# A change to a kernel

A Trainium2 kernel in raw Bass. Each change is traced through the code before it is run; then its result is given, and at the end why.

## The inputs

The reference program's inputs, by name, type and shape:

~~~text
x: float32 [2, 1024, 256]
cond_1024: float32 [2, 256]
mask_BxS_bf1: bool [2, 1024]
L0_cond_norm_g: float32 [256]
L0_cond_norm_b: float32 [256]
L0_cond_Wq: float32 [256, 256]
L0_cond_bq: float32 [256]
L0_cond_Wk: float32 [256, 256]
L0_cond_bk: float32 [256]
L0_cond_Wv: float32 [256, 256]
L0_cond_bv: float32 [256]
L0_cond_emb_W: float32 [256, 512]
L0_cond_emb_b: float32 [512]
L0_cond_sn_g: float32 [256]
L0_cond_sn_b: float32 [256]
L0_cond_out_W: float32 [256, 256]
L0_cond_out_b: float32 [256]
L1_cond_ln_g: float32 [256]
L1_cond_ln_b: float32 [256]
L1_cond_Wg: float32 [256, 256]
L1_cond_bg: float32 [256]
L1_cond_Wb: float32 [256, 256]
L1_cond_bb: float32 [256]
L1_cond_Wqkv: float32 [768, 256]
L1_cond_bqkv: float32 [768]
L1_cond_Wp: float32 [256, 256]
L1_cond_bp: float32 [256]
L1_cond_W1: float32 [1024, 256]
L1_cond_b1: float32 [1024]
L1_cond_W2: float32 [256, 1024]
L1_cond_b2: float32 [256]
L2_cond_norm1_w: float32 [256]
L2_cond_film1_w: float32 [256, 512]
L2_cond_film1_b: float32 [512]
L2_cond_q_w: float32 [256, 256]
L2_cond_q_b: float32 [256]
L2_cond_k_w: float32 [256, 256]
L2_cond_k_b: float32 [256]
L2_cond_v_w: float32 [256, 256]
L2_cond_v_b: float32 [256]
L2_cond_proj_w: float32 [256, 256]
L2_cond_proj_b: float32 [256]
L2_cond_norm2_w: float32 [256]
L2_cond_film2_w: float32 [256, 512]
L2_cond_film2_b: float32 [512]
L2_cond_mlp_w1: float32 [256, 1024]
L2_cond_mlp_b1: float32 [1024]
L2_cond_mlp_w2: float32 [1024, 256]
L2_cond_mlp_b2: float32 [256]
L3_cond_wq: float32 [256, 256]
L3_cond_bq: float32 [256]
L3_cond_wk: float32 [256, 256]
L3_cond_bk: float32 [256]
L3_cond_wv: float32 [256, 256]
L3_cond_bv: float32 [256]
L3_cond_wo: float32 [256, 256]
L3_cond_bo: float32 [256]
L3_cond_ln1_g: float32 [256]
L3_cond_ln1_b: float32 [256]
L3_cond_ada1_w: float32 [256, 512]
L3_cond_ada1_b: float32 [512]
L3_cond_ln2_g: float32 [256]
L3_cond_ln2_b: float32 [256]
L3_cond_ada2_w: float32 [256, 512]
L3_cond_ada2_b: float32 [512]
L3_cond_ff_w1: float32 [256, 1024]
L3_cond_ff_b1: float32 [1024]
L3_cond_ff_w2: float32 [1024, 256]
L3_cond_ff_b2: float32 [256]
~~~

## The kernel

This version passes the check below. Parts that the changes do not touch are left out, as marked.

~~~python
from contextlib import ExitStack
import numpy as np
import concourse.bass as bass
from concourse import mybir
F32 = mybir.dt.float32
BF16 = mybir.dt.bfloat16
U8 = mybir.dt.uint8
ACT = mybir.ActivationFunctionType
ALU = mybir.AluOpType
AX = mybir.AxisListType
P = 128
B = 2
T = 1024
D = 256
H = 16
HD = D // H
NH = B * H
CC = D // P
NT = B * T // P
TT = T // P
CW = 512
NC = B * T // CW
CT = CW // P
CPB = T // CW
FF = 4 * D
FC = FF // P
PARTS = 3
Q_PARTS = (0, 0, 0, 1, 1, 2)
K_PARTS = (0, 1, 2, 0, 1, 0)
ROW_MASK = HD * len(Q_PARTS)
ROW_MAX = ROW_MASK + 1
MAX_ROWS = ROW_MASK + 1
EXP_ROWS = ROW_MASK + 3
LDS = 4
SITES = ("l0_out", "l1", "l3_attn", "l3_mlp", "l2_attn", "l2_mlp")
AB = {n: i for i, n in enumerate(SITES)}
AB["l0_in"] = len(SITES)
NS = len(SITES)
# ... lines 39 to 50 left out
ROWS = ["bq0", "bv0", "ob0", "gate0", "gate1", "bv1", "bp1", "bg1", "bb1", "lng1", "lnb1",
# ... lines 52 to 54 left out
def build(nc, ins, out):
    ctx = ExitStack()
    with ctx:
        def sb(name, shape, dt=F32):
            return ctx.enter_context(nc.sbuf_tensor(name, shape, dt))
# ... lines 60 to 63 left out
        S = Sems()
# ... lines 65 to 67 left out
        HEADED = ("l1", "l3")
        NQK = 2 * CC * NC
        TURNED = tuple(n for n in NORMS if n != "l1_post")
        COUNTS = {
            "xh": (NORMS, NC), "transposed": (TURNED, 2 * NC), "h": (TURNED, 2 * NC),
            "pre": (ADDS, NC), "out": (ADDS, 2 * NC), "x": (ADDS, 2 * NC),
            "hid": (("l2", "l3"), FC * NC), "gelu": (("l2", "l3"), FC * NC),
# ... lines 75 to 82 stand in the diff
        for n in ("out_used", "max_turned", "max_split", "max_copied", "max_min", "max_hi"):
            COUNTS[n] = (HEADED, NH)
# ... lines 85 to 92 left out
        def at(name, stage, value):
            stages, per_stage = COUNTS[name]
            return S[name], value + stages.index(stage) * per_stage
        X = sb("X", [P, NT, D])
        hT = sb("hT", [P, CC, B * T])
        xh = sb("xh", [P, 2, CT, D])
        arena = sb("arena", [P, 4 * NT * D])
        aux = sb("aux", [P, NT * D])
# ... lines 101 to 104 left out
        wM = sb("wM", [P, 8, CC * D])
        cols = sb("cols", [P, NCOL])
        rows = sb("rows", [P, len(ROWS), D])
# ... lines 108 to 114 left out
        ab = sb("ab", [P, NS + 1, 2, CC, B])
        abrow = sb("abrow", [P, B, 2, D])
# ... lines 117 to 129 left out
        Vc = sb("Vc", [P, 2, 2 * HD, TT])
        OE = sb("OE", [P, 2, 256])
# ... lines 132 to 138 stand in the diff
        maskb = arena[:, 3 * Q4 + 2304:3 * Q4 + 2816].bitcast(BF16)
        kTs = arena[:, 0:Q4].rearrange("p (m t) -> p m t", m=CC)
        q_sb = arena[:, Q4:2 * Q4].rearrange("p (n d) -> p n d", d=D)
# ... lines 142 to 150 left out
        QS = arena[:, 0:Q4 // 2].bitcast(BF16).rearrange("p (s t) -> p s t", s=LDS)
        KS = arena[:, Q4 // 2:Q4].bitcast(BF16).rearrange("p (s t) -> p s t", s=LDS)
        PT = arena[:, Q4:2 * Q4].rearrange("p (s t) -> p s t", s=4)
# ... lines 154 to 160 stand in the diff
        PT4 = arena[:, 3 * Q4:].rearrange("p (k q) -> p k q", k=TT)
        P2 = work[:, :, :].rearrange("p (s h) t -> p s (h t)", s=2)
        G = arena[:, 0:2 * FC * CW].rearrange("p (s f t) -> p s f t", s=2, f=FC)
        wM1 = wM[:, 0:4, :].rearrange("p a b -> p (a b)").rearrange("p (k n) -> p k n", k=CC)
        wM2 = wM[:, 4:8, :].rearrange("p a b -> p (a b)").rearrange("p (f d) -> p f d", f=FC)
        PQK = nc.dram_tensor("pqk", (2, NH, HD, PARTS, T), BF16, kind="Internal").ap()
        OD = nc.dram_tensor("od", (NH, 2 * HD, T), F32, kind="Internal").ap()
        RD = nc.dram_tensor("rd", (NH, T), F32, kind="Internal").ap()
        MD = nc.dram_tensor("md", (NH, T), BF16, kind="Internal").ap()
        PS = ctx.enter_context(nc.psum_tensor("PS", [P, 8, CW], F32))
        def bank(i):
            return PS[:, i, :]
# ... lines 173 to 176 left out
        ready = {
            "l0_in": lambda e, c: e.wait_ge(S[f"x_{c}"], 16),
            "l0_out": lambda e, c: e.wait_ge(S["l0_y"], 2 * c + 2),
            "l1": lambda e, c: e.wait_ge(*at("x", "l0", 2 * c + 2)),
            "l1_post": lambda e, c: e.wait_ge(*at("x", "l1a", 2 * c + 2)),
            "l2_attn": lambda e, c: e.wait_ge(S["x_l1"], c + 1),
            "l2_mlp": lambda e, c: e.wait_ge(*at("x", "l2a", 2 * c + 2)),
# ... lines 184 to 188 left out
        def norm_stats(dve, site, src, c):
            ready[site](dve, c)
            for k in range(CT):
                n = CT * c + k
                nc.vector.bn_stats(stats[:, n, :], src[:, n, :]).then_inc(S["stats"], 1)
            done = NT * ORDER.index(site) + CT * (c + 1)
            dve.wait_ge(S["stats"], done)
            for k in range(CT):
                n = CT * c + k
                last = nc.vector.bn_aggr(mv[:, n, :], stats[:, n, :])
            last.then_inc(S["moments"], 1)
            if site in RMS:
                sl = slice(CT * c, CT * c + CT)
                dve.wait_ge(S["moments"], NC * ORDER.index(site) + c + 1)
                nc.vector.tensor_tensor(ve[:, sl], mv[:, sl, 0], mv[:, sl, 0], ALU.mult).then_inc(S["msq"], 1)
                r = 2 * (NC * (site == "l2_mlp") + c)
                dve.wait_ge(S["msq"], r + 1)
                nc.vector.tensor_tensor(mv[:, sl, 1], mv[:, sl, 1], ve[:, sl], ALU.add).then_inc(S["msq"], 1)
        def norm_rstd(pool, site, c):
            k = NC * ORDER.index(site) + c
            sl = slice(CT * c, CT * c + CT)
            if site in RMS:
                pool.wait_ge(S["msq"], 2 * (NC * (site == "l2_mlp") + c) + 2)
# ... lines 212 to 217 left out
        def norm_apply(dve, site, src, c):
            i = NC * ORDER.index(site) + c
            dve.wait_ge(S["rstd"], i + 1)
            if site == "l1_post" and c >= 2:
                dve.wait_ge(S["x_l1"], c - 1)
            elif c >= 2:
                dve.wait_ge(*at("transposed", site, 2 * (c - 1)))
            for k in range(CT):
                n = CT * c + k
                if site in RMS:
                    last = nc.vector.tensor_scalar(xh[:, c % 2, k, :], src[:, n, :], rstd[:, n:n + 1],
                                                   None, ALU.mult)
                else:
# ... lines 231 to 236 stand in the diff
                if c:
                    pe.wait_ge(*at("h", site, 2 * (c - 1) + m + 1))
# ... lines 239 to 242 left out
        def norm_modulate(act, site, c, func=ACT.Identity):
            b = c // CPB
            i = AB[site]
            for m in range(CC):
                act.wait_ge(*at("transposed", site, 2 * c + m + 1))
                nc.scalar.activation(hT[:, m, c * CW:(c + 1) * CW], bank(m), func,
                                     bias=ab[:, i, 1, m, b:b + 1],
                                     scale=ab[:, i, 0, m, b:b + 1]).then_inc(S["h"], 1)
# ... lines 251 to 254 left out
        def add_rows(pool, site, name, row):
            for c in range(NC):
                pool.wait_ge(*at("xh", site, c + 1))
# ... lines 258 to 261 left out
        def add_to_x(dve, name, c, b0):
            dve.wait_ge(*at("pre", name, c + 1))
            for p in range(2):
                n = CT * c + 2 * p
                dve.wait_ge(*at("out", name, 2 * c + p + 1))
                nc.vector.tensor_tensor(X[:, n:n + 2, :], banks2t(b0 + p), X[:, n:n + 2, :],
                                        ALU.add).then_inc(S["x"], 1)
        def project_tiles(pe, name, c, b0, lhs, w, wait_bank=True):
            nk = len(w)
            for p in range(2):
                if c and wait_bank:
                    pe.wait_ge(*at("x", name, 2 * (c - 1) + p + 1))
                for q in range(2):
                    for k in range(nk):
                        last = nc.tensor.matmul(PS[:, b0 + p, q * D:(q + 1) * D], lhs(k, 2 * p + q), w[k],
# ... lines 277 to 297 stand in the diff
            act.dma_start(ident[:, :], ins["ident"]).then_inc(S["small"], 16)
# ... lines 299 to 317 stand in the diff
            nc.vector.memset(mhalf[:, :], -0.5)
            nc.vector.memset(zeros8[:, :], 0.0)
# ... lines 320 to 322 left out
            nc.vector.tensor_copy(condBC, condT[:, :, :, None].to_broadcast([P, CC, B, P])).then_inc(S["cond_bc"], 1)
# ... lines 324 to 326 left out
        def dve_cond2(dve):
            dve.wait_ge(S["mask_u8"], 32)
            for q in (0, 32):
                nc.vector.tensor_scalar(maskf[q:q + 1, :], masku[q:q + 1, :], 1.0, 3e38, ALU.subtract,
                                        ALU.mult).then_inc(S["mask_f32"], 1)
            dve.wait_ge(S["mask_f32"], 2)
            for q in (0, 32):
                last = nc.vector.tensor_scalar(maskb[q:q + 1, :], maskf[q:q + 1, :], 10.0, None, ALU.mult)
            last.then_inc(S["mask_bias"], 1)
            dve.wait_ge(S["cond_cols"], 1)
            nc.vector.tensor_tensor(mods[:, :, :], PS[:, 5, 0:4 * NS * B].rearrange("p (i b) -> p i b", b=B),
                                    cols[:, 0:4 * NS, None].to_broadcast([P, 4 * NS, B]), ALU.add).then_inc(S["mod"], 1)
            dve.wait_ge(S["mod"], 1)
            m4 = mods[:, :, :].rearrange("p (s h c) b -> p s h c b", s=NS, h=2)
            nc.vector.tensor_scalar(modg[:, :], m4[:, :, 0], 1.0, None, ALU.add).then_inc(S["mod"], 1)
            dve.wait_ge(S["mod"], 2)
            nc.vector.tensor_copy(modg[:, 1], m4[:, 1, 0]).then_inc(S["mod"], 1)
            dve.wait_ge(S["mod"], 3)
            g = cols[:, COL_G:COL_G + 2 * NS].rearrange("p (s c) -> p s c", s=NS)
            bb = cols[:, COL_B:COL_B + 2 * NS].rearrange("p (s c) -> p s c", s=NS)
            for b in range(B):
                nc.vector.tensor_tensor(ab[:, 0:NS, 0, :, b], modg[:, :, :, b], g, ALU.mult)
                nc.vector.tensor_tensor(ab[:, 0:4, 1, :, b], modg[:, 0:4, :, b], bb[:, 0:4], ALU.mult).then_inc(S["mod"], 1)
            dve.wait_ge(S["mod"], 5)
            for b in range(B):
                nc.vector.tensor_tensor(ab[:, 0:4, 1, :, b], ab[:, 0:4, 1, :, b], m4[:, 0:4, 1, :, b], ALU.add)
                last = nc.vector.tensor_copy(ab[:, 4:6, 1, :, b], m4[:, 4:6, 1, :, b])
            last.then_inc(S["ab"], 1)
            dve.wait_ge(S["cond_rows"], 1)
            dve.wait_ge(S["rows"], 16)
            for b in range(B):
                r = rows[:, ROW["bg1"]:ROW["bb1"] + 1, :]
                nc.vector.tensor_tensor(abrow[:, b], banks2t(6 + b), r, ALU.add).then_inc(S["abrow"], 1)
                dve.wait_ge(S["abrow"], 3 * b + 1)
                nc.vector.tensor_tensor(xh[:, 1, b, :], abrow[:, b, 0], rows[:, ROW["lnb1"], :], ALU.mult).then_inc(S["abrow"], 1)
                dve.wait_ge(S["abrow"], 3 * b + 2)
                nc.vector.tensor_tensor(abrow[:, b, 0], abrow[:, b, 0], rows[:, ROW["lng1"], :], ALU.mult)
                nc.vector.tensor_tensor(abrow[:, b, 1], abrow[:, b, 1], xh[:, 1, b, :], ALU.add).then_inc(S["abrow"], 1)
            dve.wait_ge(S["w_l0"], 16)
            for b in range(B):
                gate = rows[:, ROW["gate0"] + b, :]
                nc.vector.tensor_tensor(gbias[:, b], rows[:, ROW["ob0"], :], gate, ALU.mult)
                last = nc.vector.tensor_tensor(wo_g[:, b], wA[:, 3], gate[:, None, :].to_broadcast([P, CC, D]), ALU.mult)
            last.then_inc(S["gated"], 1)
        def pe_l0(pe):
            pe.wait_ge(S["consts"], 2)
            for c in range(NC + 1):
                if c < NC:
                    norm_transpose(pe, "l0_in", c)
                if c == 0:
                    continue
# ... lines 378 to 385 stand in the diff
                        pe.wait_ge(S["l0_kT"], 2 * (d - 1) + m + 1)
                    for k in range(CC):
                        last = nc.tensor.matmul(bank(4 + m), wA[:, 1, k, m * P:(m + 1) * P], h_chunk(k, d),
                                                start=(k == 0), stop=(k == CC - 1))
                    last.then_inc(S["l0_kp"], 1)
                for p in range(2):
                    for j, w in ((0, 0), (1, 2)):
                        u = 2 * (2 * d + p) + j
                        if u >= 2:
                            pe.wait_ge(S["l0_qv"], u - 1)
                        for q in range(2):
                            for k in range(CC):
                                last = nc.tensor.matmul(PS[:, 6 + j, q * D:(q + 1) * D],
# ... lines 399 to 404 stand in the diff
                    pe.wait_ge(*at("h", "l0_in", 2 * NC)) if c == 0 else pe.wait_ge(S["l0_qT"], 2 * (c - 1) + m + 1)
                    for k in range(CT):
                        last = nc.tensor.transpose(PS[:, m, k * P:(k + 1) * P],
                                                   q_sb[:, CT * c + k, m * P:(m + 1) * P], ident[:, :])
                    last.then_inc(S["l0_qTp"], 1)
            for g in range(NT // 2):
                pe.wait_ge(S["l0_kexp"], 2 * (g // (TT // 2)) + 2)
# ... lines 412 to 419 left out
            pe.wait_ge(S["l0_kT"], 2 * NC)
            pe.wait_ge(S["l0_ekt"], NT // 2)
            for b in range(B):
                for m in range(CC):
                    for k in range(TT):
                        n = TT * b + k
                        last = nc.tensor.matmul(PS[:, 4, (CC * b + m) * P:(CC * b + m + 1) * P],
                                                ekt[:, n, m * P:(m + 1) * P], v_sb[:, n, m * P:(m + 1) * P],
# ... lines 428 to 433 stand in the diff
                if g >= 2:
                    pe.wait_ge(S["l0_y"], g - 1)
# ... lines 436 to 450 left out
                    project_tiles(pe, "l0", d, 2, lambda k, q: h_tile(k, CT * d + q),
                                  [wo_g[:, d // CPB, k, :] for k in range(CC)])
        def act_l0(act):
# ... lines 454 to 474 left out
            for c in range(NC):
                for m in range(CC):
                    act.wait_ge(S["l0_qTp"], 2 * c + m + 1)
                    nc.scalar.copy(qTs[:, m, c * CW:(c + 1) * CW], bank(m)).then_inc(S["l0_qT"], 1)
# ... lines 479 to 481 left out
            act.wait_ge(S["ab"], 1)
# ... lines 483 to 486 left out
        def dve_l0(dve):
            dve_cond(dve)
            for c in range(NC + 2):
                if c < NC:
# ... lines 491 to 498 stand in the diff
                for p in range(2):
                    g = 2 * d + p
                    for j, (dst, r) in enumerate(((q_sb, "bq0"), (v_sb, "bv0"))):
                        dve.wait_ge(S["l0_qvp"], 2 * g + j + 1)
                        nc.vector.tensor_tensor(dst[:, 2 * g:2 * g + 2, :], banks2t(6 + j),
                                                rows[:, ROW[r], None, :].to_broadcast([P, 2, D]),
                                                ALU.add).then_inc(S["l0_qv"], 1)
                    dve.wait_ge(S["l0_qv"], 2 * g + 1)
                    nc.vector.tensor_reduce(q_red[:, 2 * g:2 * g + 2, 0, :], q_heads(g), AX.X,
                                            ALU.max).then_inc(S["l0_qmax"], 1)
            for b in range(B):
                for m in range(CC):
                    i = CC * b + m
                    dve.wait_ge(S["l0_kT"], 2 * (CPB * b + CPB - 1) + m + 1)
                    nc.vector.tensor_reduce(k_nmax[:, i:i + 1], kTs[:, m, b * T:(b + 1) * T], AX.X, ALU.max,
                                            negate=True).then_inc(S["l0_kmax"], 1)
            for g in range(NT // 2):
                sl = q_red[:, 2 * g:2 * g + 2, 1, :]
                dve.wait_ge(S["l0_qexp"], g + 1)
# ... lines 518 to 523 stand in the diff
                nc.vector.tensor_copy(ekt[:, 2 * g:2 * g + 2, :], banks2t(2 + g % 2)).then_inc(S["l0_ekt"], 1)
            dve.wait_ge(S["l0_kexp"], B * CC)
            nc.vector.reciprocal(k_sum[:, :], k_sum[:, :]).then_inc(S["l0_kinv"], 1)
            dve.wait_ge(S["l0_kinv"], 1)
            dve.wait_ge(S["l0_ctxp"], 1)
            for b in range(B):
                for m in range(CC):
                    i = CC * b + m
                    nc.vector.scalar_tensor_tensor(ctx_sb[:, b, m, :], PS[:, 4, i * P:(i + 1) * P],
                                                   k_sum[:, i:i + 1], bdmask[:, :], ALU.mult,
                                                   ALU.mult).then_inc(S["l0_ctx"], 1)
            for c in range(NC + 2):
                if c < NC:
                    norm_stats(dve, "l0_out", q_sb, c)
                if 1 <= c <= NC:
# ... lines 539 to 544 stand in the diff
                norm_rstd(pool, "l0_in", c)
            for g in range(NT // 2):
# ... lines 547 to 550 left out
            for g in range(NT // 2):
                pool.wait_ge(S["l0_qinv"], g + 1)
                nc.gpsimd.tensor_tensor(q_heads(g), q_heads(g),
                                        q_red[:, 2 * g:2 * g + 2, 1, :, None].to_broadcast([P, 2, H, HD]),
                                        ALU.mult).then_inc(S["l0_qn"], 1)
# ... lines 556 to 559 left out
        HEADS = {
# ... lines 561 to 563 left out
        SITE = {"l1": "l1", "l3": "l3_attn"}
        LAYER = {"l1": 0, "l3": 1}
        def pe_qkv(pe, L):
            w, rot = HEADS[L]["w"], HEADS[L]["rope"]
# ... lines 568 to 622 left out
        def dve_split(dve, L, i, stage):
            if stage == 0:
                if HEADS[L]["rope"]:
                    j, c = i % (2 * CC), i // (2 * CC)
                    t0 = (c % CPB) * CW
# ... lines 628 to 640 left out
                    nc.vector.tensor_tensor(work[:, i % 2, :], work[:, i % 2, :], work[:, 2 + i % 2, :],
                                            ALU.add).then_inc(S["rot"], 1)
# ... lines 643 to 652 left out
        def act_qkv(act, L):
# ... lines 654 to 662 left out
            act_split(act, L, NQK - 1, 1)
        def dve_qkv(dve, L):
# ... lines 665 to 674 stand in the diff
                for j in range(2 * CC):
                    i = 2 * CC * d + j
# ... lines 677 to 681 left out
                for p in range(2):
                    dve.wait_ge(*at("vp", L, 2 * d + p + 1))
                    for q in range(2):
                        k = (CT * d + 2 * p + q) % TT
                        last = nc.vector.tensor_tensor(
                            Vh[:, b * H:(b + 1) * H, :, k],
                            PS[:, 2 + p, q * D:(q + 1) * D].rearrange("p (h d) -> p h d", h=H),
# ... lines 689 to 696 stand in the diff
                t0 = (c % CPB) * CW
                sp.wait_ge(*at("part2", L, i + 1))
                sp.dma_start(PQK[qk, h0:h0 + H // 2, :, :, t0:t0 + CW].rearrange("h d s t -> (h d) s t"),
                             parts[:, i % 4, :, :]).then_inc(S[f"pqk_{i % 4}"], 16)
        def v(it, per_head, e, const=0):
            k = per_head * e + const
            return k if it is None else it * (4 * per_head) + k
# ... lines 704 to 716 left out
        def head_at(it, e):
            return e if it is None else it * 4 + e
# ... lines 719 to 735 stand in the diff
                    pe.wait_ge(*at("out_used", L, v(it, 1, e, -1)))
                nc.tensor.transpose(PS[:, 6 + e % 2, 256:320].bitcast(BF16)[0:16, 0:P], msplit[:, e % 4, :],
# ... lines 738 to 748 left out
            def values(it, e, t):
# ... lines 750 to 754 left out
                for j in range(4):
                    last = nc.tensor.matmul(PS[32 * j:32 * j + 32, 6 + e % 2, 0:256], Vc[:, e % 2, :, t],
                                            PT[:, t % 4, 256 * j:256 * j + 256], start=(t == 0), stop=(t == TT - 1))
                last.then_inc(S["values"], 1)
# ... lines 759 to 766 stand in the diff
                        values(it, e - 1, TT - 1)
                    if t == 3 and not last_of(it, e, 1):
                        max_turn(it, e + 1)
# ... lines 770 to 783 stand in the diff
            def turned(it, e):
                act.wait_ge(*at("max_turned", L, v(it, 1, e, 1)))
                nc.scalar.copy(mrow[:, e % 4, :], PS[:, 6 + e % 2, 256:320].bitcast(BF16)[0:16, 0:P]
                               ).then_inc(S["max_copied"], 1)
            def out_copy(it, e):
                act.wait_ge(*at("values", L, v(it, 8, e, 8)))
                if it is not None or e >= 2:
                    act.wait_ge(*at(f"stored_{e % 2}", L, v2(it, e - 2, 16)))
                nc.scalar.copy(OE[:, e % 2, :], PS[:, 6 + e % 2, 0:256]).then_inc(S["out_used"], 1)
            def step(it, e):
                for t in range(TT):
# ... lines 795 to 797 left out
                    nc.scalar.activation(PT[:, t % 4, :], bank2(2 * (t % 2)), ACT.Exp,
                                         scale=HEADS[L]["scale"]).then_inc(S["exp"], 1)
# ... lines 800 to 828 left out
        def sp_heads(sp, L):
            def stack(it, e):
                s = e % LDS
                i = head_at(it, e)
                if it is not None or e >= LDS:
                    sp.wait_ge(*at("scores", L, v(it, 8, e, 8 - 8 * LDS)))
                for qk, dst in ((0, QS), (1, KS)):
                    groups = [(0, 3), (3, 5), (5, 6)]
                    for lo, hi in groups:
                        rows_ = dst[HD * lo:HD * hi, s, :]
                        if qk == 0:
                            src = PQK[qk, bass.ds(i, 1), :, Q_PARTS[lo], :].to_broadcast([hi - lo, HD, T])
                        else:
                            src = PQK[qk, bass.ds(i, 1), :, 0:hi - lo, :].rearrange("i d s t -> i s d t")
                        sp.dma_start(rows_, src).then_inc(S[f"stack_{s}"], 16)
                if L == "l3":
                    sp.dma_start(KS[ROW_MASK:ROW_MASK + 1, s, :], MD[bass.ds(i, 1), :]
                                 ).then_inc(S[f"stack_{s}"], 16)
            def head_v(it, e):
                if it is not None or e >= 2:
                    sp.wait_ge(*at("values", L, v(it, 8, e, -8)))
                sp.dma_start(Vc[:, e % 2, 0:HD, :], Vh[:, bass.ds(head_at(it, e), 1), :, :]
                             ).then_inc(S[f"head_v_{e % 2}"], 16)
            def store(it, e):
                sp.wait_ge(*at("out_used", L, v(it, 1, e, 1)))
                i = head_at(it, e)
                sp.dma_start(OD[bass.ds(i, 1)].rearrange("i r (j t) -> i j r t", j=4), OE[:, e % 2, :]
                             ).then_inc(S[f"stored_{e % 2}"], 16)
            def max_row(it, e):
# ... lines 858 to 864 stand in the diff
                    head_v(it, e + 1)
                if it is not None or e:
# ... lines 867 to 906 stand in the diff
            for m in range(CC):
# ... lines 908 to 924 stand in the diff
                if c == 0:
                    pe.wait_ge(*at("max_used", L, 16 * NH))
                project_tiles(pe, XN[L], c, 4,
                              lambda k, q: OTn[:, c % 2, k, q * P:(q + 1) * P],
# ... lines 929 to 943 stand in the diff
                    norm_rstd(pool, "l1_post", c)
                if c == 0:
# ... lines 946 to 948 left out
                pool.wait_ge(*at("xh", "l1_post", d + 1))
# ... lines 950 to 955 left out
        def pe_l2(pe):
            pe.wait_ge(S["w_l2"], 16)
            for c in range(NC + 1):
# ... lines 959 to 963 left out
                pe.wait_ge(*at("h", "l2_attn", 2 * d + 2))
# ... lines 965 to 1034 left out
        def act_l2(act):
# ... lines 1036 to 1045 left out
            for n in range(NT + 1):
# ... lines 1047 to 1054 left out
                if n and n % CT == 0:
                    c = n // CT - 1
                    for m in range(CC):
# ... lines 1058 to 1060 left out
                        nc.scalar.copy(OTn[:, c % 2, m, :], bank(6)).then_inc(S["l2_oT"], 1)
        def l2_turn_copy(eng, n, half):
            q = n % CT
            eng.wait_ge(S["l2_turned"], 2 * n + half + 1)
            if n >= CT and q == 0:
                eng.wait_ge(S["l2_op"], 2 * (n // CT))
            src = PS[:, 4 + half, :].rearrange("p (k q) -> p k q", k=4)
            dst = PT4[:, 4 * half:4 * half + 4, q * P:(q + 1) * P]
            if half:
                nc.scalar.copy(dst, src).then_inc(S["l2_turn_used"], 1)
            else:
# ... lines 1072 to 1081 stand in the diff
                        dve.wait_ge(S["l2_vp"], g + 1)
                        nc.vector.tensor_tensor(V2[:, 2 * g:2 * g + 2, :], banks2t(2 + p),
                                                rows[:, ROW["bv2"], None, :].to_broadcast([P, 2, D]),
                                                ALU.add).then_inc(S["l2_v"], 1)
            def maximum(n):
# ... lines 1087 to 1090 left out
                nc.vector.tensor_scalar(nm2[:, n:n + 1], nm2[:, n:n + 1], D ** -0.5, None,
                                        ALU.mult).then_inc(S["l2_max"], 1)
            maximum(0)
            for n in range(NT):
# ... lines 1095 to 1097 left out
                nc.vector.reciprocal(rinv2[:, n:n + 1], sum2[:, n:n + 1]).then_inc(S["l2_rinv"], 1)
                l2_turn_copy(dve, n, 0)
                if n % CT == CT - 1:
# ... lines 1101 to 1103 left out
                    for p in range(2):
                        dve.wait_ge(*at("out", "l2a", 2 * c + p + 1))
                        for q in range(2):
                            k = CT * c + 2 * p + q
# ... lines 1108 to 1113 stand in the diff
                if c < NC:
                    norm_transpose(pe, site, c)
                if 1 <= c <= NC:
                    d = c - 1
                    pe.wait_ge(*at("h", site, 2 * d + 2))
                    if d == 0:
                        pe.wait_ge(*at("x", {"l2": "l2a", "l3": "l3a"}[L], 2 * NC))
                        if L == "l3":
                            pe.wait_ge(*at("out_used", "l3", NH))
# ... lines 1123 to 1135 left out
        def act_mlp(act, L, site, col):
            for c in range(NC + 1):
                if c < NC:
                    norm_modulate(act, site, c)
                if c:
# ... lines 1141 to 1143 left out
                    for f in range(FC):
                        act.wait_ge(*at("hid", L, FC * d + f + 1))
                        nc.scalar.activation(G[:, d % 2, f, :], bank(4 + (FC * d + f) % 4), ACT.Gelu,
# ... lines 1147 to 1163 stand in the diff
            sp.wait_ge(*at("x", "l1a", 2 * NC))
            sp.dma_start(wB[:, 0:6], ins["w_l3"].rearrange("w (k p) n -> p w k n", p=P)).then_inc(S["w_l3"], 16)
            sp.wait_ge(*at("x", "l2a", 2 * NC))
            sp.dma_start(rope, ins["rope"].rearrange("a p t -> p a t")).then_inc(S["rope"], 16)
# ... lines 1168 to 1174 stand in the diff
                sp.dma_start(out.rearrange("b (n p) d -> p (b n) d", p=P)[:, CT * c:CT * c + CT, :],
                             X[:, CT * c:CT * c + CT, :]).then_inc(S["stored"], 16)
# ... lines 1177 to 1190 left out
        @block.vector
        def _(dve):
# ... lines 1193 to 1205 stand in the diff
            def row(name):
                return lambda b: rows[:, ROW[name], :]
# ... lines 1208 to 1221 left out
            pool_heads(pool, "l3")
            rstds("l3_mlp")
# ... lines 1224 to 1230 stand in the diff
            pe_heads_out(pe, "l1")
            pe_l2(pe)
# ... lines 1233 to 1237 left out
def kernel(**inputs):
# ... lines 1239 to 1260 left out
    rows = np.stack([l(0, "bq"), l(0, "bv"), l(0, "out_b"), a["cond_1024"][0], a["cond_1024"][1],
                     bqkv[2], l(1, "bp"), l(1, "bg"), l(1, "bb"), l(1, "ln_g"), l(1, "ln_b"),
                     l(2, "v_b"), l(2, "proj_b"), l(2, "mlp_b2"), l(3, "bv"), l(3, "bo"), l(3, "ff_b2")])
    cond_w = np.concatenate([l(0, "emb_W"), l(1, "Wg").T, l(1, "Wb").T, halves(l(3, "ada1_w")),
                             halves(l(3, "ada2_w")), l(2, "film1_w"), l(2, "film2_w")], axis=1)
    rot = HD // 2
# ... lines 1267 to 1291 left out
    ins = {k[3:]: nc.dram_tensor(k, x.shape, mybir.dt.from_np(x.dtype), kind="ExternalInput").ap()
# ... lines 1293 to 1297 left out
~~~

## The check

Each version is built for the chip and then run in the instruction-level simulator with its race detector on. The run must end, and the outputs must be finite and agree with the reference within bounds. A version can fail by a data race, a semaphore race, a deadlock, NaN or inf, wrong values, a read of memory that it has not written, or a refusal by the build. The simulator fills memory that was never written with NaN and refuses most reads of bytes that still belong to an earlier tile.

## Change 1, to the kernel above

~~~diff
--- before.py
+++ after.py
@@ -75,8 +75,8 @@
             "v": (HEADED, 2 * NC), "vp": (HEADED, 2 * NC),
             "max_used": (HEADED, 2 * TT * NH), "max_scores": (HEADED, 2 * TT * NH),
             "exp": (HEADED, TT * NH), "scores": (HEADED, TT * NH), "values": (HEADED, TT * NH),
-            "sums": (HEADED, 16), "sums_inv": (HEADED, 1), "sums_back": (HEADED, 16),
-            "sums_raw": (HEADED, 1), "on": (HEADED, NC), "ones": (HEADED, 1), "rot": (("l3",), NQK),
+            "sums": (HEADED, 16 * B), "sums_inv": (HEADED, B), "sums_back": (HEADED, 16 * B),
+            "sums_raw": (HEADED, B), "on": (HEADED, NC), "ones": (HEADED, 1), "rot": (("l3",), NQK),
         }
         for n in ("qkp", "qk_used", "r1", "part0", "part1", "part2"):
             COUNTS[n] = (HEADED, NQK)
@@ -132,7 +132,8 @@
         k_nmax = sb("k_nmax", [P, CC * B])
         k_sum = sb("k_sum", [P, CC * B])
         Q4 = NT * D
-        condW = arena[:, 0:CC * NS * 2 * D].rearrange("p (k n) -> p k n", k=CC)
+        condW = (wM[:, :, :].rearrange("p a b -> p (a b)").rearrange("p (k n) -> p k n", k=CC),
+                 aux[:, 0:CC * 4 * D].rearrange("p (k n) -> p k n", k=CC))
         condBC = arena[:, 3 * Q4:3 * Q4 + CC * B * P].rearrange("p (k b m) -> p k b m", k=CC, b=B)
         maskf = arena[:, 3 * Q4 + 1024:3 * Q4 + 2048]
         masku = arena[:, 3 * Q4 + 2048:3 * Q4 + 2304].bitcast(U8)
@@ -154,7 +155,7 @@
         Vh = arena[:, 2 * Q4:3 * Q4].rearrange("p (i d k) -> p i d k", i=NH, d=HD)
         OTn = aux[:, 0:2 * CC * CW].rearrange("p (s m t) -> p s m t", s=2, m=CC)
         RT = aux[:, 2 * CC * CW:].rearrange("p (s m t) -> p s m t", s=2, m=CC)
-        Rs = arena[:, 3 * Q4:3 * Q4 + 256]
+        Rs = arena[:, 3 * Q4:3 * Q4 + B * P].rearrange("p (b t) -> p b t", b=B)
         QT2 = arena[:, 0:Q4].rearrange("p (m t) -> p m t", m=CC)
         KT2 = arena[:, Q4:2 * Q4].rearrange("p (m t) -> p m t", m=CC)
         V2 = arena[:, 2 * Q4:3 * Q4].rearrange("p (n d) -> p n d", d=D)
@@ -231,6 +232,13 @@
                     last = nc.vector.tensor_scalar(xh[:, c % 2, k, :], src[:, n, :], mv[:, n, 0:1],
                                                    rstd[:, n:n + 1], ALU.subtract, ALU.mult)
             last.then_inc(S["xh"], 1)
+        def norm_ahead(dve, site, src, c, lag=1):
+            norm_stats(dve, site, src, c)
+            if 0 <= c - lag < 2:
+                norm_apply(dve, site, src, c - lag)
+        def norm_rest(dve, site, src, c):
+            if 2 <= c < NC:
+                norm_apply(dve, site, src, c)
         def norm_transpose(pe, site, c):
             pe.wait_ge(*at("xh", site, c + 1))
             for m in range(CC):
@@ -277,21 +285,25 @@
                                                 start=(k == 0), stop=(k == nk - 1))
                 last.then_inc(S["out"], 1)
         def sp_loads(sp):
-            sp.dma_start(condW, ins["cond_w"].rearrange("(k p) n -> p k n", p=P)).then_inc(S["w_cond"], 16)
             for c in range(NC):
                 sp.dma_start(X[:, CT * c:CT * c + CT, :],
                              ins["x"].rearrange("b (n p) d -> p (b n) d", p=P)[:, CT * c:CT * c + CT, :]
                              ).then_inc(S[f"x_{c}"], 16)
             sp.dma_start(wA[:, 0:4], ins["w_l0"].rearrange("w (k p) n -> p w k n", p=P)).then_inc(S["w_l0"], 16)
+            for part, w in enumerate(condW):
+                sp.dma_start(w, ins["cond_w"].rearrange("(k p) n -> p k n", p=P)[:, :, part * 8 * D:part * 8 * D + w.shape[2]]
+                             ).then_inc(S["w_cond"], 16)
             sp.dma_start(masku[0:1], ins["mask"][0:1, :]).then_inc(S["mask_u8"], 16)
             sp.dma_start(masku[32:33], ins["mask"][1:2, :]).then_inc(S["mask_u8"], 16)
             sp.dma_start(wB[:, 0:4], ins["w_l1"].rearrange("w (k p) n -> p w k n", p=P)).then_inc(S["w_l1"], 16)
-            sp.dma_start(wM1, ins["w_m2a"].rearrange("(k p) n -> p k n", p=P)).then_inc(S["w_m2"], 16)
-            sp.dma_start(wM2, ins["w_m2b"].rearrange("(k p) n -> p k n", p=P)).then_inc(S["w_m2"], 16)
             sp.wait_ge(S["mask_bias"], 1)
             for b in range(B):
                 sp.dma_start(MD[b * H:(b + 1) * H, :],
                              maskb[32 * b:32 * b + 1, None, :].to_broadcast([1, H, T])).then_inc(S["mask_dram"], 16)
+        def sp_loads_later(sp):
+            sp.wait_ge(S["cond_cols"], 1)
+            sp.dma_start(wM1, ins["w_m2a"].rearrange("(k p) n -> p k n", p=P)).then_inc(S["w_m2"], 16)
+            sp.dma_start(wM2, ins["w_m2b"].rearrange("(k p) n -> p k n", p=P)).then_inc(S["w_m2"], 16)
         def act_loads(act):
             act.dma_start(cols[:, :], ins["cols"]).then_inc(S["small"], 16)
             act.dma_start(condT[:, :, :], ins["condT"]).then_inc(S["small"], 16)
@@ -299,19 +311,22 @@
             act.dma_start(bdmask[:, :], ins["bdmask"]).then_inc(S["small"], 16)
             act.dma_start(rows[:, :, :], ins["rows"].partition_broadcast(P)).then_inc(S["rows"], 16)
         def pe_cond(pe):
-            pe.wait_ge(S["w_cond"], 16)
+            pe.wait_ge(S["w_cond"], 32)
+            pe.wait_ge(S["l0_kT"], 2 * NC)
+            pe.wait_ge(S["l0_qv"], 4 * NC)
             pe.wait_ge(S["small"], 64)
             pe.wait_ge(S["scond"], 1)
             pe.wait_ge(S["cond_bc"], 1)
             for b in range(B):
                 for k in range(CC):
                     last = nc.tensor.matmul(bank(6 + b), condBC[:, k, b, :],
-                                            condW[:, k, 2 * D:4 * D], start=(k == 0), stop=(k == CC - 1))
+                                            condW[0][:, k, 2 * D:4 * D], start=(k == 0), stop=(k == CC - 1))
             last.then_inc(S["cond_rows"], 1)
             for i in range(4 * NS):
                 c = scond if i < 4 else condT
+                w, j = (condW[0], i) if i < 16 else (condW[1], i - 16)
                 for k in range(CC):
-                    last = nc.tensor.matmul(PS[:, 5, i * B:(i + 1) * B], condW[:, k, i * P:(i + 1) * P],
+                    last = nc.tensor.matmul(PS[:, 5, i * B:(i + 1) * B], w[:, k, j * P:(j + 1) * P],
                                             c[:, k, :], start=(k == 0), stop=(k == CC - 1))
             last.then_inc(S["cond_cols"], 1)
         def dve_cond(dve):
@@ -378,8 +393,6 @@
                 d = c - 1
                 if d == 0:
                     pe.wait_ge(S["w_l0"], 16)
-                    pe.wait_ge(S["ab"], 1)
-                    pe.wait_ge(S["abrow"], 6)
                 pe.wait_ge(*at("h", "l0_in", 2 * d + 2))
                 for m in range(CC):
                     if d:
@@ -399,6 +412,7 @@
                                                         h_tile(k, CT * d + 2 * p + q), wA[:, w, k, :],
                                                         start=(k == 0), stop=(k == CC - 1))
                         last.then_inc(S["l0_qvp"], 1)
+            pe_cond(pe)
             for c in range(NC):
                 pe.wait_ge(S["l0_qn"], 2 * c + 2)
                 for m in range(CC):
@@ -428,6 +442,7 @@
                                                 start=(k == 0), stop=(k == TT - 1))
             last.then_inc(S["l0_ctxp"], 1)
             pe.wait_ge(S["l0_ctx"], 4)
+            pe.wait_ge(S["abrow"], 6)
             pe.wait_ge(S["l0_qT"], 2 * NC)
             pe.wait_ge(S["l0_qv"], 4 * NC)
             for g in range(NT // 2):
@@ -491,8 +506,6 @@
                     norm_stats(dve, "l0_in", X, c)
                 if 1 <= c <= NC:
                     norm_apply(dve, "l0_in", X, c - 1)
-                if c == 1:
-                    dve_cond2(dve)
                 if c < 2:
                     continue
                 d = c - 2
@@ -518,6 +531,7 @@
                 nc.vector.tensor_reduce(sl, q_heads(g), AX.X, ALU.add).then_inc(S["l0_qsum"], 1)
                 dve.wait_ge(S["l0_qsum"], g + 1)
                 nc.vector.reciprocal(sl, sl).then_inc(S["l0_qinv"], 1)
+            dve_cond2(dve)
             dve.wait_ge(S["mask_dram"], 32)
             for g in range(NT // 2):
                 dve.wait_ge(S["l0_ektp"], g + 1)
@@ -539,6 +553,7 @@
                     norm_apply(dve, "l0_out", q_sb, c - 1)
                 if c >= 2:
                     add_to_x(dve, "l0", c - 2, 2)
+                    norm_ahead(dve, "l1", X, c - 2)
         def pool_l0(pool):
             pool.wait_ge(S["consts"], 1)
             for c in range(NC):
@@ -665,10 +680,7 @@
             two_ones = float(np.array([0x3F803F80], np.uint32).view(np.float32)[0])
             nc.vector.memset(arena[ROW_MASK:EXP_ROWS, 0:Q4], two_ones).then_inc(S["ones"], 1)
             for c in range(NC + 2):
-                if c < NC:
-                    norm_stats(dve, SITE[L], X, c)
-                if 1 <= c <= NC:
-                    norm_apply(dve, SITE[L], X, c - 1)
+                norm_rest(dve, SITE[L], X, c - 1)
                 if c < 2:
                     continue
                 d = c - 2
@@ -689,8 +701,8 @@
                             rows[:, ROW[HEADS[L]["bv"]], :].rearrange("p (h d) -> p h d", h=H), ALU.add)
                     last.then_inc(S["v"], 1)
             dve_split(dve, L, NQK - 1, 2)
-        def sp_qkv(sp, L):
-            for i in range(NQK):
+        def sp_parts(sp, L, pieces):
+            for i in pieces:
                 j, c = i % (2 * CC), i // (2 * CC)
                 qk, m = j // 2, j % 2
                 h0 = (c // CPB) * H + m * (H // 2)
@@ -719,17 +731,16 @@
         def last_of(it, e, ahead):
             return it is None and e + ahead >= NH
         def pe_heads(pe, L):
-            def max_tile(it, e, t):
+            def max_tile(it, e, t, half):
                 s = e % LDS
-                if t == 0:
+                if t == 0 and half == 0:
                     pe.wait_ge(*at(f"stack_{s}", L, v4(it, e, 16 * HEADS[L]["loads"])))
-                for half in range(2):
-                    r = 2 * t + half
-                    if it is not None or 16 * e + r >= 2:
-                        pe.wait_ge(*at("max_used", L, v(it, 16, e, r - 1)))
-                    nc.tensor.matmul(bank(4 + half), QS[0:MAX_ROWS, s, t * P:(t + 1) * P],
-                                     KS[0:MAX_ROWS, s, half * CW:(half + 1) * CW],
-                                     start=True, stop=True).then_inc(S["max_scores"], 1)
+                r = 2 * t + half
+                if it is not None or 16 * e + r >= 2:
+                    pe.wait_ge(*at("max_used", L, v(it, 16, e, r - 1)))
+                nc.tensor.matmul(bank(4 + half), QS[0:MAX_ROWS, s, t * P:(t + 1) * P],
+                                 KS[0:MAX_ROWS, s, half * CW:(half + 1) * CW],
+                                 start=True, stop=True).then_inc(S["max_scores"], 1)
             def max_turn(it, e):
                 pe.wait_ge(*at("max_split", L, v(it, 1, e, 1)))
                 if it is not None or e >= 2:
@@ -759,8 +770,10 @@
             def step(it, e):
                 for t in range(TT):
                     if not last_of(it, e, 2):
-                        max_tile(it, e + 2, t)
+                        max_tile(it, e + 2, t, 0)
                     scores(it, e, t)
+                    if not last_of(it, e, 2):
+                        max_tile(it, e + 2, t, 1)
                     if t:
                         values(it, e, t - 1)
                     elif it is not None or e:
@@ -770,14 +783,15 @@
             if L == "l1":
                 pe.wait_ge(S["consts"], 2)
             pe.wait_ge(*at("ones", L, 1))
-            pe.wait_ge(*at("h", SITE[L], 2 * NC))
             pe.wait_ge(*at("qk_used", L, NQK))
-            pe.wait_ge(*at("v", L, 2 * NC))
             for e in range(2):
                 for t in range(TT):
-                    max_tile(None, e, t)
+                    for half in range(2):
+                        max_tile(None, e, t, half)
                 if e == 0:
                     max_turn(None, 0)
+            pe.wait_ge(*at("h", SITE[L], 2 * NC))
+            pe.wait_ge(*at("v", L, 2 * NC))
             heads_loop(pe, step)
             values(None, NH - 1, TT - 1)
         def act_heads(act, L):
@@ -858,7 +872,30 @@
                 sp.wait_ge(*at("max_copied", L, v(it, 1, e, 1)))
                 sp.dma_start(QS[ROW_MAX:ROW_MAX + 2, e % LDS, :].rearrange("p (t c) -> p t c", t=TT),
                              mrow[:, e % 4, :]).then_inc(S[f"max_row_{e % LDS}"], 16)
+            def sums(b):
+                sp.dma_start(Rs[:, b, :], OD[b * H:(b + 1) * H, HD, :].rearrange("i (j t) -> i j t", j=TT)
+                             ).then_inc(S["sums"], 16)
+            def sums_back(b):
+                sp.wait_ge(*at("sums_inv", L, b + 1))
+                sp.dma_start(RD[b * H:(b + 1) * H, :].rearrange("i (j t) -> i j t", j=TT), Rs[:, b, :]
+                             ).then_inc(S["sums_back"], 16)
+                sp.wait_ge(*at("sums_back", L, 16 * (b + 1)))
+                for c in range(b * CPB, (b + 1) * CPB):
+                    t0 = (c % CPB) * CW
+                    for m in range(CC):
+                        h0 = b * H + m * (H // 2)
+                        sp.dma_start(RT[:, c % 2, m, :],
+                                     RD[h0:h0 + H // 2, None, t0:t0 + CW].to_broadcast([H // 2, HD, CW])
+                                     ).then_inc(S[f"heads_out_{c % 2}"], 16)
             def step(it, e):
+                if it is None and e == NH - 3:
+                    for s in range(2):
+                        sp.wait_ge(*at(f"stored_{s}", L, 16 * (H // 2)))
+                    sums(0)
+                    for c in range(CPB):
+                        load_out(sp, L, c)
+                if it is None and e == NH - 1:
+                    sums_back(0)
                 if not last_of(it, e, 3):
                     stack(it, e + 3)
                 if not last_of(it, e, 1):
@@ -867,40 +904,35 @@
                     store(it, e - 1)
                 if not last_of(it, e, 1):
                     max_row(it, e + 1)
+            sp_parts(sp, L, range(NQK // B))
             sp.wait_ge(*at("ones", L, 1))
             if L == "l1":
                 for s in range(LDS):
-                    sp.dma_start(KS[ROW_MASK:ROW_MASK + 1, s, :].bitcast(F32), ins["zeros"]).then_inc(S["zero_rows"], 16)
+                    sp.dma_start(KS[ROW_MASK:ROW_MASK + 1, s, :].bitcast(F32), ins["zeros"]
+                                 ).then_inc(S["zero_rows"], 16)
                 sp.wait_ge(S["zero_rows"], 16 * LDS)
             else:
                 sp.wait_ge(S["mask_dram"], 32)
-            sp.wait_ge(*at("v", L, 2 * NC))
+            for s in range(4):
+                sp.wait_ge(*at(f"pqk_{s}", L, 16 * (NQK // B // 4)))
+            for e in range(3):
+                stack(None, e)
+            sp.wait_ge(*at("v", L, NC))
+            head_v(None, 0)
+            sp_parts(sp, L, range(NQK // B, NQK))
             for s in range(4):
                 sp.wait_ge(*at(f"pqk_{s}", L, 16 * (NQK // 4)))
-            for e in range(3):
-                stack(None, e)
-            head_v(None, 0)
+            sp.wait_ge(*at("v", L, 2 * NC))
             max_row(None, 0)
             heads_loop(sp, step)
             store(None, NH - 1)
             for s in range(2):
                 sp.wait_ge(*at(f"stored_{s}", L, 16 * (NH // 2)))
-            sp.dma_start(Rs, OD[:, HD, :].rearrange("i (j t) -> i j t", j=4)).then_inc(S["sums"], 16)
-            for c in range(2):
+            sums(1)
+            for c in range(CPB, NC):
+                sp.wait_ge(*at("out", XN[L], 2 * (c - 1)))
                 load_out(sp, L, c)
-            sp.wait_ge(*at("sums_inv", L, 1))
-            sp.dma_start(RD.rearrange("i (j t) -> (i j) t", j=4), Rs).then_inc(S["sums_back"], 16)
-            sp.wait_ge(*at("sums_back", L, 16))
-            for c in range(NC):
-                if c >= 2:
-                    sp.wait_ge(*at("out", XN[L], 2 * (c - 1)))
-                    load_out(sp, L, c)
-                b, t0 = c // CPB, (c % CPB) * CW
-                for m in range(CC):
-                    h0 = b * H + m * (H // 2)
-                    sp.dma_start(RT[:, c % 2, m, :],
-                                 RD[h0:h0 + H // 2, None, t0:t0 + CW].to_broadcast([H // 2, HD, CW])
-                                 ).then_inc(S[f"heads_out_{c % 2}"], 16)
+            sums_back(1)
         XN = {"l1": "l1a", "l3": "l3a"}
         def load_out(sp, L, c):
             b, t0 = c // CPB, (c % CPB) * CW
@@ -908,17 +940,29 @@
                 h0 = b * H + m * (H // 2)
                 sp.dma_start(OTn[:, c % 2, m, :], OD[h0:h0 + H // 2, 0:HD, t0:t0 + CW]
                              ).then_inc(S[f"heads_out_{c % 2}"], 16)
-        def dve_heads_out(dve, L):
-            dve.wait_ge(*at("sums", L, 16))
-            nc.vector.reciprocal(Rs, Rs).then_inc(S["sums_raw"], 1)
-            dve.wait_ge(*at("sums_raw", L, 1))
-            nc.vector.tensor_scalar(Rs, Rs, HEADS[L]["rsum"], None, ALU.mult).then_inc(S["sums_inv"], 1)
-            for c in range(NC):
+        def dve_heads_out(dve, L, after):
+            def invert(b):
+                r = Rs[:, b, :]
+                dve.wait_ge(*at("sums", L, 16 * (b + 1)))
+                nc.vector.reciprocal(r, r).then_inc(S["sums_raw"], 1)
+                dve.wait_ge(*at("sums_raw", L, b + 1))
+                nc.vector.tensor_scalar(r, r, HEADS[L]["rsum"], None, ALU.mult).then_inc(S["sums_inv"], 1)
+            def divide(c):
                 dve.wait_ge(*at(f"heads_out_{c % 2}", L, 64 * (c // 2 + 1)))
                 nc.vector.tensor_tensor(OTn[:, c % 2], OTn[:, c % 2], RT[:, c % 2], ALU.mult).then_inc(S["on"], 1)
-                if c:
-                    add_to_x(dve, XN[L], c - 1, 4)
-            add_to_x(dve, XN[L], NC - 1, 4)
+            invert(0)
+            for c in range(CPB):
+                divide(c)
+            for c in range(CPB):
+                add_to_x(dve, XN[L], c, 4)
+            invert(1)
+            for c in range(CPB):
+                norm_ahead(dve, after, X, c)
+            for c in range(CPB, NC):
+                divide(c)
+            for c in range(CPB, NC):
+                add_to_x(dve, XN[L], c, 4)
+                norm_ahead(dve, after, X, c)
         def pe_heads_out(pe, L):
             for c in range(NC):
                 pe.wait_ge(*at("on", L, c + 1))
@@ -929,15 +973,13 @@
                               [HEADS[L]["w"][:, 3, k, :] for k in range(CC)])
         def dve_l1_post(dve):
             for c in range(NC + 2):
-                if c < NC:
-                    norm_stats(dve, "l1_post", X, c)
-                if 1 <= c <= NC:
-                    norm_apply(dve, "l1_post", X, c - 1)
+                norm_rest(dve, "l1_post", X, c - 1)
                 if c >= 2:
                     d = c - 2
                     sl = X[:, CT * d:CT * d + CT, :]
                     dve.wait_ge(S["l1_mod"], 2 * d + 2)
                     nc.vector.tensor_tensor(sl, sl, xh[:, d % 2], ALU.add).then_inc(S["x_l1"], 1)
+                    norm_ahead(dve, "l2_attn", X, d, lag=2)
         def pool_l1_post(pool):
             for c in range(NC + 1):
                 if c < NC:
@@ -1072,10 +1114,7 @@
                 nc.vector.tensor_copy(dst, src).then_inc(S["l2_turn_used"], 1)
         def dve_l2(dve):
             for c in range(NC + 2):
-                if c < NC:
-                    norm_stats(dve, "l2_attn", X, c)
-                if 1 <= c <= NC:
-                    norm_apply(dve, "l2_attn", X, c - 1)
+                norm_rest(dve, "l2_attn", X, c - 1)
                 if c >= 2:
                     for p in range(2):
                         g = 2 * (c - 2) + p
@@ -1108,6 +1147,7 @@
                             last = nc.vector.scalar_tensor_tensor(X[:, k, :], PS[:, 7, q * D:(q + 1) * D],
                                                                   rinv2[:, k:k + 1], X[:, k, :], ALU.mult, ALU.add)
                         last.then_inc(S["x"], 1)
+                    norm_ahead(dve, "l2_mlp", X, c)
         def pe_mlp(pe, L, site):
             pe.wait_ge(S["w_m" + L[1]], 32)
             for c in range(NC + 2):
@@ -1147,17 +1187,16 @@
                                              bias=cols[:, col + f:col + f + 1]).then_inc(S["gelu"], 1)
         def dve_mlp(dve, L, site):
             for c in range(NC + 3):
-                if c < NC:
-                    norm_stats(dve, site, X, c)
-                if 1 <= c <= NC:
-                    norm_apply(dve, site, X, c - 1)
+                norm_rest(dve, site, X, c - 1)
                 if c >= 3:
                     add_to_x(dve, MLP[L], c - 3, 2)
+                    if L == "l2":
+                        norm_ahead(dve, "l3_attn", X, c - 3)
         block = ctx.enter_context(nc.Block())
         @block.sync
         def _(sp):
             sp_loads(sp)
-            sp_qkv(sp, "l1")
+            sp_loads_later(sp)
             sp_heads(sp, "l1")
             sp.wait_ge(*at("x", "l0", 2 * NC))
             sp.dma_start(wA[:, 0:4], ins["w_l2"].rearrange("w (k p) n -> p w k n", p=P)).then_inc(S["w_l2"], 16)
@@ -1168,7 +1207,6 @@
             sp.wait_ge(*at("x", "l2m", 2 * NC))
             sp.dma_start(wM1, ins["w_m3a"].rearrange("(k p) n -> p k n", p=P)).then_inc(S["w_m3"], 16)
             sp.dma_start(wM2, ins["w_m3b"].rearrange("(k p) n -> p k n", p=P)).then_inc(S["w_m3"], 16)
-            sp_qkv(sp, "l3")
             sp_heads(sp, "l3")
             for c in range(NC):
                 sp.wait_ge(*at("x", "l3m", 2 * c + 2))
@@ -1193,13 +1231,13 @@
             dve_l0(dve)
             dve_qkv(dve, "l1")
             dve_heads(dve, "l1")
-            dve_heads_out(dve, "l1")
+            dve_heads_out(dve, "l1", "l1_post")
             dve_l1_post(dve)
             dve_l2(dve)
             dve_mlp(dve, "l2", "l2_mlp")
             dve_qkv(dve, "l3")
             dve_heads(dve, "l3")
-            dve_heads_out(dve, "l3")
+            dve_heads_out(dve, "l3", "l3_mlp")
             dve_mlp(dve, "l3", "l3_mlp")
         @block.gpsimd
         def _(pool):
@@ -1224,7 +1262,6 @@
             add_rows(pool, "l3_mlp", "l3m", row("b23"))
         @block.tensor
         def _(pe):
-            pe_cond(pe)
             pe_l0(pe)
             pe_qkv(pe, "l1")
             pe_heads(pe, "l1")
~~~

### Trace

1. Hunks in order.
 - COUNTS: `sums`, `sums_inv`, `sums_back`, `sums_raw` are scaled by B.
 - `condW` moves from arena to `wM` plus `aux[0:2048]`. `Rs` becomes [P, 2, 128].
 - New `norm_ahead` and `norm_rest` (`stats`, `moments`, `xh`).
 - `sp_loads`: cond_w goes in two pieces. The wM1/wM2 loads move to `sp_loads_later`, behind `cond_cols`.
 - `pe_cond` gets new waits and split weights, and moves into `pe_l0` after the projections (banks 5, 6, 7). The `ab` and `abrow` waits leave the loop; `abrow` reappears after `l0_ctx`.
 - `dve_cond2` moves behind the q sums. The l0_out loop gains `norm_ahead(dve, "l1", X, c - 2)`.
 - `dve_qkv` uses `norm_rest`. `sp_qkv` becomes `sp_parts`, called in halves from `sp_heads`.
 - `max_tile` is split by half (banks 4, 5), and PE waits move. Sums and output loads go per batch at e=29 and e=31.
 - `dve_heads_out`, `dve_l1_post`, `dve_l2` and `dve_mlp` use the ahead/rest pair. Block calls are adjusted.

2. Shapes of condW. `wM` is 8*512 = 4096 elements, so k=2 gives n=2048 = 8*D. The aux piece is 2*1024. cond_w has 12*256 = 3072 columns, and 2048 + 1024 matches. Columns i<16 end at 16*128 = 2048, and i=16..23 give j=0..7 in 1024 columns. The row weights `2*D:4*D` are in piece 0. `w_cond` reaches 32 and PE waits for 32. These agree.

3. Can the wM reload overtake the cond matmuls? `sp.wait_ge(S["cond_cols"], 1)` stands before both loads. Matmuls complete in program order by the Trainium skill's TensorE page, so the cond_rows matmuls that precede them are also finished. That line closes it.

4. Does `pe_cond` in its new place deadlock or collide? It waits `l0_kT` 8 (ACT's copies out of banks 4 and 5) and `l0_qv` 16 (DVE's adds out of banks 6 and 7). DVE makes those adds in its first loop, before `dve_cond2`. `cond_bc` is incremented in `dve_cond`, earlier still. PE therefore reaches `cond_cols` without needing anything from `dve_cond2`. DVE's q-sum loop needs `l0_qexp`, whose ACT lines are left out; no printed line ties it to `ab`.
 Banks 5, 6 and 7 are read by DVE (mods, abrow). In between, the printed PE lines use banks 0, 1 and 4, and the ekt copy reads banks 2 and 3. PE waits `abrow` 6 before the later l0_y work. No collision shows in the printed lines.

5. `dve_cond2` borrows `xh[:, 1, b, :]`. The earlier user of that slot is l0_in chunk 3, read by PE transposes. DVE waits `cond_rows` 1, which PE signals after all l0_in transposes, so the scratch write is ordered. `mask_bias` is incremented before the first `cond_cols` wait, so SP can finish the MD writes and go on.

6. Now `norm_ahead` in the l0_out loop. The whole loop is:
 `for c in range(NC + 2):`
 `if c < NC: norm_stats(dve, "l0_out", q_sb, c)`
 `norm_apply(dve, "l0_out", q_sb, c - 1)` for 1..NC
 `if c >= 2: add_to_x(dve, "l0", c - 2, 2)` and then `norm_ahead(dve, "l1", X, c - 2)`.
 NC=4, CT=4, NT=16. Are the cumulative semaphore values still met when two sites interleave?
 `norm_stats` issues four `bn_stats`, each `.then_inc(S["stats"], 1)`, then `dve.wait_ge(S["stats"], done)` with `done = NT * ORDER.index(site) + CT * (c + 1)`. This counts all sites in ORDER as wholly issued before the present one. ORDER's definition is among the left-out lines. The old execution order l0_in, l0_out, l1 fits these waits exactly with indices 0, 1, 2.

7. Trips by hand. After l0_in: 16.
 - c=0: l0_out chunk 0, total 20, done = 16+4 = 20, met.
 - c=1: total 24, done 24, met. Apply l0_out 0.
 - c=2: total 28, done 28, met. Apply l0_out 1. `add_to_x` chunk 0 gives x for l0 = 2, so `ready["l1"]` (x at 2) passes. `norm_ahead("l1", X, 0)` then issues four more: total 32. Its wait is 16*2 + 4*1 = 36.
 The missing four are l0_out chunk 3, issued by the same DVE stream at c=3, beyond this wait.

8. Could another stream supply the four? The only printed increment of `stats` is the `bn_stats` in `norm_stats`, called on the DVE stream. The printed blocks of the other engines do not call it. A smaller ORDER index for l1 would make the wait reachable, but the count is cumulative over execution and l1 ran third, so a smaller index would have left the old waits guarding nothing. The DVE stream stands at 32 against 36 for ever.

9. What follows it? PE needs more `x` and `xh` of l0_out, Pool needs `moments`, and ACT waits on PE, so all block. Had the wait passed, the apply of l1 chunk 0 at c=3 would precede the l0_out apply of chunk 3 at c=4. That disorders the cumulative `xh` count as well.

10. Other users of `norm_ahead`. In `dve_heads_out` every stat of the earlier sites is already issued, and the same site runs chunks 0..3 in order. In `dve_l1_post`, l1_post stats were all made ahead, so l2_attn stats follow in order. `dve_l2` makes l2_mlp stats after all of l2_attn's, and `dve_mlp` for l2 makes l3_attn's after all of l2_mlp's. Only the l0 loop still runs its own site's stats while a later site begins.

11. Per-batch sums. At e=29, stores up to head 27 are issued, and `stored_s` at 128 covers heads 0..15. `sums(0)` moves 16*8*128 elements into 128*128. `sums_back(0)` waits `sums_inv` 1, which DVE gives after `dve_heads`. DVE's maxima run ahead of PE by two heads, so e=31 on SP need not block them: the last `max_row` was issued at e=30. What else occupies arena 3*Q4 and aux during the heads is partly left out.

12. Weighing. The wait of 36 against a reachable 32 is met on every schedule, in layer 0, before any of the heads changes run. The earlier moved pieces (condW, pe_cond, dve_cond2) close in the printed lines. The forecast is a hang of the vector stream at the first l1 statistics, with the other engines blocked behind it.

Verdict before the run: it deadlocks (chance of passing: 4 in 100).

### Result

The version failed with a data race.

~~~text
RaceCondition: Single-core race (core 0)
READ(rows) without proper synchronization with prior op WRITE(rows) that updates rows to 16, but this READ only waited on rows >= 0. The prior op is SDMA packets on HWDGE queue of Activation (qActDynamicHW) engines 0,1,2,3,4,5,6,7,8,9,10,11,12,13,14,15 (#4 on engine 0).
Prior Instruction I-766 : ACT DMACopy out=[dt.float32@rows_set:[[4352, 128], [1, 4352]]] in=[dt.float32@in_rows_set:[[0, 128], [1, 4352]]] queue=qActDynamicHW mode=Copy oob_is_err=True cce_op=AluOpType.bypass single_packet=False ant_dge_precooked=True  update:S[rows]+=16
Current Instruction I-2109 : DVE TensorTensor wait:S[l0_qvp]>=1 out=[dt.float32@arena_set+4096:[[16384, 128], [1, 512]]] in=[dt.float32@PS_set+3072:[[4096, 128], [1, 512]], dt.float32@rows_set:[[4352, 128], [0, 2], [1, 256]]] op=AluOpType.add  update:S[l0_qv]++1
~~~

## Trying a fix

The DMA into `rows` (I-766, on the Activation queue) raises `rows` by 16. The DVE `tensor_tensor` of `dve_l0` (I-2109) adds the `bq0` row into `q_sb`; its `l0_qvp` wait comes from PE, which never waited for `rows`. The printed DVE wait for `rows` at 16 stands in `dve_cond2`. That call ran at c == 1, before the first add at c == 2; the change moved it behind all `bq0` and `bv0` adds. DVE needs the wait before its first add; at g == 0 it covers both rows and leaves `dve_cond2` late. The patch also mends the deadlock of trace step 7, which lies behind this race: l1 statistics must follow all of l0_out's, so their `norm_ahead` calls move behind that loop.

~~~diff
--- before.py
+++ after.py
@@ -512,4 +512,6 @@
                 for p in range(2):
                     g = 2 * d + p
+                    if g == 0:
+                        dve.wait_ge(S["rows"], 16)
                     for j, (dst, r) in enumerate(((q_sb, "bq0"), (v_sb, "bv0"))):
                         dve.wait_ge(S["l0_qvp"], 2 * g + j + 1)
@@ -554,5 +556,6 @@
                 if c >= 2:
                     add_to_x(dve, "l0", c - 2, 2)
-                    norm_ahead(dve, "l1", X, c - 2)
+            for c in range(NC):
+                norm_ahead(dve, "l1", X, c)
         def pool_l0(pool):
             pool.wait_ge(S["consts"], 1)
~~~

The `rows` DMA needs nothing from DVE, so the new wait ends and orders every later DVE read. After the l0_out loop `stats` stands at 32, so l1 chunk 0 brings it to the 36 it waits for. All l0 adds are then done, so both `xh` slots are free, and `norm_rest` still supplies chunks 2 and 3. The risk left is a further fault in moved waits or in left-out buffers of the heads. Chance of passing: 70 in 100.

The patched version passed the check.

The run confirms that the wait at `g == 0` ends the race; the patched version was not run on a chip. The second hunk was not tested alone, and its 32 against 36 rests on ORDER, whose lines are left out. It cures more widely than the count needs: l0_out's last statistics come at c=3, yet all l1 `norm_ahead` calls now follow the whole loop, so their interleaving with the l0 adds is given up.

## Why change 1 failed

The deciding rule is in the Trainium skill's DMA page: landed data is known only by the full completion count. Before the change, DVE's own wait in `dve_cond2`, although written for `abrow`, stood ahead of every bias add. PE's `abrow` wait, which had carried the same order indirectly, left that place too. A chip could read the bias before it lands. How often it would do so was not measured.

The trace in hindsight. Step 5 followed `dve_cond2` to its new place, and step 1 listed the waits that left the PE loop. No step listed the waits that DVE lost from its old place. Step 4 said "DVE makes those adds in its first loop, before `dve_cond2`" and checked only for deadlock and bank collisions. It assumed the adds' other operand was ready. The printed add reads `rows[:, ROW[r], None, :]`.

Steps 6 to 8 recount correctly: at c=2, 32 increments stand against a wait for 36, if ORDER places l1 third. That hang is likely but no run showed it, since the race is met earlier. Step 12 erred in ranking the hang first and in saying the earlier moved pieces close.

To carry over. When a block that contains waits is moved later on an engine, list each wait in it and check every instruction it now follows for reads and writes that only that wait ordered, directly or through another engine's wait, reads of DMA-loaded constants among them.
